# Attention scores in two matmul passes: split query and key operands packed across both partition halves

A Trainium2 kernel in raw Bass, reviewed for correctness before it was run.

## The reference

~~~python
import numpy as np
import jax
import jax.numpy as jnp
def _softmax(x, axis=-1):
    return jax.nn.softmax(x, axis=axis)
def _gelu(x):
    return jax.nn.gelu(x, approximate=True)
def _silu(x):
    return jax.nn.silu(x)
def _sigmoid(x):
    return jax.nn.sigmoid(x)
def _layernorm(x, axis=-1, eps=1e-05):
    m = jnp.mean(x, axis=axis, keepdims=True)
    v = jnp.var(x, axis=axis, keepdims=True)
    return (x - m) / jnp.sqrt(v + eps)
def _scatter_add(tgt, idx, src, axis=0):
    return tgt.at[idx].add(src)
def _segment_sum(src, seg, n):
    return jax.ops.segment_sum(src, seg, n)
kernel_name = 'mk_gnn_ffn_d1_gnn_r8_fc57de'
def setup_inputs(seed: int=0):
    np.random.seed(seed)
    _w = jnp.asarray
    def _rec_inputs():
        import jax
        import jax.numpy as jnp
        _gk = jax.random.key(seed)
        x = -0.0005963 + 1.001 * jax.random.normal(jax.random.fold_in(_gk, 1), (384, 1024), jnp.float32)
        _s = jax.random.randint(jax.random.fold_in(_gk, 2), (3072,), 0, 384, jnp.int32)
        _d = jax.random.randint(jax.random.fold_in(_gk, 3), (3072,), 0, 384, jnp.int32)
        _loop = jnp.arange(384, dtype=jnp.int32)
        src = jnp.concatenate([_s, _d, _loop])
        dst = jnp.concatenate([_d, _s, _loop])
        _o = jnp.argsort(dst, stable=True)
        src = src[_o]
        dst = dst[_o]
        edge_type_5 = jax.random.randint(jax.random.fold_in(_gk, 12), (6528,), 0, 5, jnp.int32)
        return (x, src, dst, edge_type_5)
    x, src, dst, edge_type_5 = _rec_inputs()
    def _L0_gnn_setup():
        import jax, jax.numpy as jnp
        import numpy as np
        N = 384
        E = 12288
        IN_F = 1024
        OUT_F = 1024
        H = 16
        D = OUT_F // H
        NUM_ETYPES = 4
        def _build_mask(edge_index, edge_type, edge_type_weights, dtype):
            src, dst = (edge_index[0], edge_index[1])
            w = jax.nn.softplus(edge_type_weights)
            mask = jnp.full((N, N), -jnp.inf, dtype=dtype)
            mask = mask.at[src, dst].set(w[edge_type - 1])
            diag = jnp.diagonal(mask)
            idx = jnp.arange(N)
            mask = mask.at[idx, idx].set(jnp.where(jnp.isneginf(diag), w[3], diag))
            return mask
        key = jax.random.key(seed)
        ks = jax.random.split(key, 20)
        p = lambda k, shape: jax.random.normal(k, shape, dtype=jnp.float32) * 0.02
        return {'x': jax.random.normal(ks[0], (N, IN_F), dtype=jnp.float32), 'edge_index': jax.random.randint(ks[1], (2, E), 0, N), 'edge_type': jax.random.randint(ks[2], (E,), 1, NUM_ETYPES + 1), 'edge_type_weights': jnp.ones((NUM_ETYPES,), jnp.float32) + 0.1 * jax.random.normal(ks[3], (NUM_ETYPES,), dtype=jnp.float32), 'wq': p(ks[4], (OUT_F, IN_F)), 'bq': p(ks[5], (OUT_F,)), 'wk': p(ks[6], (OUT_F, IN_F)), 'bk': p(ks[7], (OUT_F,)), 'wv': p(ks[8], (OUT_F, IN_F)), 'bv': p(ks[9], (OUT_F,)), 'wiq': p(ks[10], (OUT_F, OUT_F)), 'biq': p(ks[11], (OUT_F,)), 'wik': p(ks[12], (OUT_F, OUT_F)), 'bik': p(ks[13], (OUT_F,)), 'wiv': p(ks[14], (OUT_F, OUT_F)), 'biv': p(ks[15], (OUT_F,)), 'wo': p(ks[16], (OUT_F, OUT_F)), 'bo': p(ks[17], (OUT_F,))}
    _L0_gnn_all = _L0_gnn_setup()
    _L0_gnn_in = {k: v for k, v in _L0_gnn_all.items() if k in ('edge_type_weights', 'wq', 'bq', 'wk', 'bk', 'wv', 'bv', 'wiq', 'biq', 'wik', 'bik', 'wiv', 'biv', 'wo', 'bo')}
    del _L0_gnn_all
    def _L0_ffn_setup():
        import jax, jax.numpy as jnp
        import numpy as np
        QMAX = 127.0
        def _ste_round(v):
            return v + jax.lax.stop_gradient(jnp.round(v) - v)
        def _act_fake_quant(x, clip_factor):
            scale = jax.nn.sigmoid(clip_factor) * jnp.max(jnp.abs(x)) / QMAX
            return jnp.clip(_ste_round(x / scale), -QMAX - 1.0, QMAX) * scale
        def _weight_fake_quant(w):
            scale = jnp.max(jnp.abs(w), axis=1, keepdims=True) / QMAX
            return jnp.clip(_ste_round(w / scale), -QMAX - 1.0, QMAX) * scale
        key = jax.random.key(seed)
        k1, k2, k3, k4 = jax.random.split(key, 4)
        B, S, H, I = (8, 1024, 1024, 352)
        return {'x': jax.random.normal(k1, (B, S, H), dtype=jnp.float32), 'clip_x': jnp.full((1,), 4.0, dtype=jnp.float32), 'clip_down': jnp.full((1,), 4.0, dtype=jnp.float32), 'w_gate': jax.random.normal(k2, (I, H), dtype=jnp.float32) * 0.02, 'w_up': jax.random.normal(k3, (I, H), dtype=jnp.float32) * 0.02, 'w_down': jax.random.normal(k4, (H, I), dtype=jnp.float32) * 0.02}
    _L0_ffn_all = _L0_ffn_setup()
    _L0_ffn_in = {k: v for k, v in _L0_ffn_all.items() if k in ('clip_x', 'clip_down', 'w_gate', 'w_up', 'w_down')}
    del _L0_ffn_all
    return {'x': x, 'src': src, 'dst': dst, 'edge_type_5': edge_type_5, 'L0_gnn_edge_type_weights': _L0_gnn_in['edge_type_weights'], 'L0_gnn_wq': _L0_gnn_in['wq'], 'L0_gnn_bq': _L0_gnn_in['bq'], 'L0_gnn_wk': _L0_gnn_in['wk'], 'L0_gnn_bk': _L0_gnn_in['bk'], 'L0_gnn_wv': _L0_gnn_in['wv'], 'L0_gnn_bv': _L0_gnn_in['bv'], 'L0_gnn_wiq': _L0_gnn_in['wiq'], 'L0_gnn_biq': _L0_gnn_in['biq'], 'L0_gnn_wik': _L0_gnn_in['wik'], 'L0_gnn_bik': _L0_gnn_in['bik'], 'L0_gnn_wiv': _L0_gnn_in['wiv'], 'L0_gnn_biv': _L0_gnn_in['biv'], 'L0_gnn_wo': _L0_gnn_in['wo'], 'L0_gnn_bo': _L0_gnn_in['bo'], 'L0_ffn_clip_x': _L0_ffn_in['clip_x'], 'L0_ffn_clip_down': _L0_ffn_in['clip_down'], 'L0_ffn_w_gate': _L0_ffn_in['w_gate'], 'L0_ffn_w_up': _L0_ffn_in['w_up'], 'L0_ffn_w_down': _L0_ffn_in['w_down']}
def reference(x, src, dst, edge_type_5, L0_gnn_edge_type_weights, L0_gnn_wq, L0_gnn_bq, L0_gnn_wk, L0_gnn_bk, L0_gnn_wv, L0_gnn_bv, L0_gnn_wiq, L0_gnn_biq, L0_gnn_wik, L0_gnn_bik, L0_gnn_wiv, L0_gnn_biv, L0_gnn_wo, L0_gnn_bo, L0_ffn_clip_x, L0_ffn_clip_down, L0_ffn_w_gate, L0_ffn_w_up, L0_ffn_w_down):
    import jax
    import jax.numpy as jnp
    def _L0_gnn_ref(x, edge_index, edge_type, edge_type_weights, wq, bq, wk, bk, wv, bv, wiq, biq, wik, bik, wiv, biv, wo, bo):
        import jax, jax.numpy as jnp
        import numpy as np
        N = 384
        E = 12288
        IN_F = 1024
        OUT_F = 1024
        H = 16
        D = OUT_F // H
        NUM_ETYPES = 4
        def _build_mask(edge_index, edge_type, edge_type_weights, dtype):
            src, dst = (edge_index[0], edge_index[1])
            w = jax.nn.softplus(edge_type_weights)
            mask = jnp.full((N, N), -jnp.inf, dtype=dtype)
            mask = mask.at[src, dst].set(w[edge_type - 1])
            diag = jnp.diagonal(mask)
            idx = jnp.arange(N)
            mask = mask.at[idx, idx].set(jnp.where(jnp.isneginf(diag), w[3], diag))
            return mask
        q = x @ wq.T + bq
        k = x @ wk.T + bk
        v = x @ wv.T + bv
        q2 = (q @ wiq.T + biq).reshape(N, H, D).transpose(1, 0, 2)
        k2 = (k @ wik.T + bik).reshape(N, H, D).transpose(1, 0, 2)
        v2 = (v @ wiv.T + biv).reshape(N, H, D).transpose(1, 0, 2)
        mask = _build_mask(edge_index, edge_type, edge_type_weights, x.dtype)
        scale = 1.0 / np.sqrt(D).astype(np.float32)
        scores = jnp.einsum('hnd,hmd->hnm', q2, k2) * scale + mask[None]
        attn = jax.nn.softmax(scores, axis=-1)
        out = jnp.einsum('hnm,hmd->hnd', attn, v2)
        out = out.transpose(1, 0, 2).reshape(N, OUT_F)
        return out @ wo.T + bo
    def _L0_ffn_ref(x, clip_x, clip_down, w_gate, w_up, w_down):
        import jax, jax.numpy as jnp
        import numpy as np
        QMAX = 127.0
        def _ste_round(v):
            return v + jax.lax.stop_gradient(jnp.round(v) - v)
        def _act_fake_quant(x, clip_factor):
            scale = jax.nn.sigmoid(clip_factor) * jnp.max(jnp.abs(x)) / QMAX
            return jnp.clip(_ste_round(x / scale), -QMAX - 1.0, QMAX) * scale
        def _weight_fake_quant(w):
            scale = jnp.max(jnp.abs(w), axis=1, keepdims=True) / QMAX
            return jnp.clip(_ste_round(w / scale), -QMAX - 1.0, QMAX) * scale
        xq = _act_fake_quant(x, clip_x[0])
        gate = jnp.einsum('bsh,ih->bsi', xq, _weight_fake_quant(w_gate))
        up = jnp.einsum('bsh,ih->bsi', xq, _weight_fake_quant(w_up))
        h = _act_fake_quant(jax.nn.silu(gate) * up, clip_down[0])
        return jnp.einsum('bsi,hi->bsh', h, _weight_fake_quant(w_down))
    edge_index = jnp.stack([src, dst])
    x = x + _L0_gnn_ref(_layernorm(x, axis=-1), edge_index, edge_type_5, L0_gnn_edge_type_weights, L0_gnn_wq, L0_gnn_bq, L0_gnn_wk, L0_gnn_bk, L0_gnn_wv, L0_gnn_bv, L0_gnn_wiq, L0_gnn_biq, L0_gnn_wik, L0_gnn_bik, L0_gnn_wiv, L0_gnn_biv, L0_gnn_wo, L0_gnn_bo)
    x = x + _L0_ffn_ref(_layernorm(x, axis=-1)[None], L0_ffn_clip_x, L0_ffn_clip_down, L0_ffn_w_gate, L0_ffn_w_up, L0_ffn_w_down)[0]
    return x
_drawn_inputs = setup_inputs
def setup_inputs(seed=0):
    import zlib
    import numpy as np
    out = dict(_drawn_inputs(seed))
    spreads = {}
    factors = {'L0_gnn_edge_type_weights': 5.653,
     'L0_gnn_wq': 4.047,
     'L0_gnn_bq': 8.0,
     'L0_gnn_wk': 4.03,
     'L0_gnn_bk': 8.0,
     'L0_gnn_bv': 4.995,
     'L0_gnn_wiq': 4.0,
     'L0_gnn_biq': 8.0,
     'L0_gnn_wik': 4.014,
     'L0_gnn_bik': 8.0,
     'L0_gnn_biv': 3.63}
    for name, (base, spread) in spreads.items():
        noise = np.random.default_rng([zlib.crc32(name.encode()), seed]).standard_normal(out[name].shape)
        drawn = base * np.exp(spread * noise) if base else spread * noise
        out[name] = jnp.asarray(drawn.astype(out[name].dtype))
    for name, factor in factors.items():
        out[name] = (out[name] * factor).astype(out[name].dtype)
    return out
~~~

## The kernel before

This version passed the check below.

Parts that the change does not touch are left out, as marked.

~~~python
from contextlib import ExitStack
import concourse.bass as bass
from concourse import mybir
F32 = mybir.dt.float32
F32R = mybir.dt.float32r
BF16 = mybir.dt.bfloat16
F16 = mybir.dt.float16
I32 = mybir.dt.int32
ALU = mybir.AluOpType
ACT = mybir.ActivationFunctionType
X_AXIS = mybir.AxisListType.X
AXES = (X_AXIS, mybir.AxisListType.XY)
P = 128
N = 384
NT = N // P
C = 1024
KT = C // P
PAIRS = 8
D = 64
HC = C // 2
E = 6528
EPS = 7
EC = 8 * EPS
ONE_HOT = (7, 6)
I_F = 352
I_TILES = [(0, P), (P, P), (2 * P, I_F - 2 * P)]
IT = len(I_TILES)
RING = 4
STAGE = 2
CV, CIV, CQ, CK, CPAIR, CO = 0, 8, 16, 24, 32, 48
CHUNKS = 56
AHEAD = 2
MAGIC = 1.5 * 2.0 ** 23
NO_EDGE = -1e30
QMAX = 127.0
LN_EPS = 1e-5
SCALE = 1.0 / D ** 0.5
BIAS_V, BIAS_Q, BIAS_K, BIAS_IQ, BIAS_IK, BIAS_IV = (KT * i for i in range(6))
CODE_LOW = -108
def gnn_ffn(nc, x, weights, biases, bias_o, edge_cols, edge_rows, edge_w, clips,
            w_gate_up, w_down, key_rows, down_scale_row, out):
    with ExitStack() as ctx:
        def sb(name, shape, dt):
            return ctx.enter_context(nc.sbuf_tensor(name, shape, dt))
        def sem(name):
            return ctx.enter_context(nc.semaphore(name))
        X = sb("X", [P, NT, C], F32)
        XT = [sb(f"XT{i}", [P, KT, N], F32R) for i in range(2)]
        AT = [sb(f"AT{i}", [P, KT, N], F32R) for i in range(2)]
        QT = [sb(f"QT{i}", [P, KT, N], F32R) for i in range(2)]
        V2 = sb("V2", [P, NT, C], F32)
        stage = sb("stage", [P, STAGE, C], F32)
        ring = [sb(f"ring{i}", [P, RING, C], F32R) for i in range(2)]
        scratch = sb("scratch", [P, 3 * NT * N], F32)
        PT = [[sb(f"PT{h}{i}", [P, NT, N], F32R) for i in range(2)] for h in range(2)]
        QP = [[sb(f"QP{h}{i}", [P, N], F32R) for i in range(2)] for h in range(2)]
        KP = [sb(f"KP{i}", [P, N], F32R) for i in range(2)]
        VP = [sb(f"VP{i}", [P, NT, P], F32R) for i in range(2)]
        guT = sb("guT", [P, KT, 2 * I_F], BF16)
        wdT = sb("wdT", [P, IT, C], BF16)
        ident = sb("ident", [P, P], F32)
        wide = sb("wide", [P, 5 * P], BF16)
        tri = sb("tri", [P, P], BF16)
        iota = sb("iota", [P, N], F16)
        ones = sb("ones", [1, P], F32)
        bias = sb("bias", [P, 6 * KT], F32)
        edges = sb("edges", [P, 3, EC], I32)
        edge_row = sb("edge_row", [EC, 2, P], I32)
        key_row = sb("key_row", [EC, P], F32)
        ecol = sb("ecol", [P, 8, EC], F32)
        code_e = sb("code_e", [P, EC], I32)
        dup = sb("dup", [P, EC], F32)
        diag = sb("diag", [P, P], BF16)
        ew = sb("ew", [P, 8, 4], F32)
        clip = sb("clip", [P, 4, 2], F32)
        stats = sb("stats", [P, NT, 2, 6], F32)
        mv = sb("mv", [P, NT, 2], F32)
        rs = sb("rs", [P, 6, NT], F32)
        smx = sb("smx", [P, 4, 2 * NT], F32)
        wsc = sb("wsc", [P, 3, 2 * IT], F32)
        kinds = sb("kinds", [P, 4], F32)
# ... lines 82 to 85 left out
        PS = ctx.enter_context(nc.psum_tensor("PS", [P, 8, HC], F32))
        PROJ, TPOSE, SCORE, OUT = 0, 2, 4, 6
        ACC = 4
# ... lines 89 to 96 left out
        SM = [scratch[:, h * NT * N:(h + 1) * NT * N].rearrange("p (t n) -> p t n", t=NT) for h in range(2)]
# ... lines 98 to 110 left out
        WO, GATE, UP, DOWN, RED = (0, 4, 6), (0, 1, 2), (3, 6, 7), (0, 1, 2, 3, 6, 7), ((2, 3), (4, 5))
# ... lines 112 to 135 left out
        t_low = sem("t_low")
        proj_high = sem("proj_high")
        proj_low = sem("proj_low")
        acc_free = sem("acc_free")
        keys_made = sem("keys_made")
# ... lines 141 to 189 left out
        class Chain:
            def __init__(self, eng, s):
                self.eng, self.sem, self.n = eng, s, 0
            def link(self, ins):
                ins.then_inc(self.sem, 1)
                self.n = self.n + 1
# ... lines 196 to 265 left out
        def _(pool):
# ... lines 267 to 283 left out
            def low(c, slot):
                pool.wait_ge(w_high, c + 1)
                pool.tensor_tensor(ring[1][:, slot, :], stage[:, slot % STAGE, :],
                                   ring[0][:, slot, :].bitcast(F32), ALU.subtract).then_inc(w_low, 1)
            for c in range(CIV):
                low(c, c % RING)
# ... lines 290 to 292 left out
                if c >= 2:
                    m, hf = (c - 2) // 2, c % 2
                    cs = slice(hf * HC, (hf + 1) * HC)
                    pool.tensor_tensor(X[:, m, cs], X[:, m, cs], bo_bc[:, cs], ALU.add).then_inc(bo_added, 1)
            with pool.Fori(0, 6) as i:
                for j in range(4):
# ... lines 299 to 301 left out
            def spare_low(c):
                pool.wait_ge(w_high, c + 1)
                high, low_part = wo_chunk(c - CO)
                pool.tensor_tensor(low_part, stage[:, c % STAGE, :], high.bitcast(F32), ALU.subtract).then_inc(w_low, 1)
            def pair_v(u):
                pool.wait_ge(o_full, 2 * u + 1)
                pool.tensor_copy(VP[0][:, :, :], V2[:, :, bass.ds(u * P, P)]).then_inc(vp_high, 1)
                pool.wait_ge(vp_high, u + 1)
                pool.sem_inc(vp_seen, 1)
                pool.tensor_tensor(VP[1][:, :, :], V2[:, :, bass.ds(u * P, P)],
                                   VP[0][:, :, :].bitcast(F32), ALU.subtract).then_inc(vp_low, 1)
            pair_v(0)
            with pool.Fori(0, 3) as i:
# ... lines 315 to 324 left out
            for t in range(0, 2 * NT, 2):
                pool.wait_ge(d_scaled, t + 1)
                pool.tensor_tensor(X[:, t // 2, 0:HC], X[:, t // 2, 0:HC], V2[:, t // 2, 0:HC], ALU.add
                                   ).then_inc(y_out[0], 1)
        @block.scalar
        def _(act):
# ... lines 331 to 333 left out
            act.dma_start(edges[:, :, :], edge_cols).then_inc(edges_in, 16)
            act.dma_start(bias[:, :], biases).then_inc(small_in, 16)
            act.dma_start(ew[:, 0, :], edge_w.rearrange("(a n) -> a n", a=1).to_broadcast([P, 4])
                          ).then_inc(small_in, 16)
# ... lines 338 to 360 left out
            def early(dst, chunk0, bias0):
                with act.Fori(0, 2) as i:
                    for j in range(4):
                        high(2 * i + ((chunk0 + AHEAD + j) // 2), 4 * i + (chunk0 + AHEAD + j), (j + AHEAD) % RING)
                        act.wait_ge(w_used, 4 * i + (RING + chunk0 + j + 1))
                        act.activation(dst[0][:, bass.ds(4 * i + j, 1), :].rearrange("p k n -> p (k n)"),
                                       PS[:, PROJ + j % 2, 0:N], ACT.Identity,
                                       bias=bias[:, bass.ds(4 * i + (bias0 + j), 1)]).then_inc(proj_high, 1)
            act.wait_ge(small_in, 3 * 16)
            early(AT, CV, BIAS_V)
            act.wait_ge(bo_added, 2 * NT)
            with act.Fori(0, 2) as i:
                for j in range(4):
                    high(2 * i + ((CIV + AHEAD + j) // 2), 4 * i + (CIV + AHEAD + j), (j + AHEAD) % RING)
                    if j == 3:
                        act.wait_ge(w_used, 4 * i + (RING + CIV + 4))
                        for m in range(NT):
                            act.activation(V2[:, m, bass.ds(i * HC, HC)], PS[:, ACC + m, :], ACT.Copy
                                           ).then_inc(acc_free, 1)
                    act.wait_ge(ffn_full, 4 * i + (j + 1))
                    if j < IT:
                        i0, iw = I_TILES[j]
                        act.activation(guT[:, :, bass.ds(I_F * i + i0, iw)], gu_ps[:, :, 0:iw], ACT.Copy)
                    for t, (_, iw) in enumerate(I_TILES):
                        ins = act.activation(wdT[0:iw, t, bass.ds(4 * P * i + j * P, P)], dn_ps[0:iw, t, :], ACT.Copy)
                    ins.then_inc(ffn_evac, 1)
            chain.step(act.activation(ew[:, 1, :], ew[:, 0, :], ACT.Abs))
            chain.step(act.activation(ew[:, 2, :], ew[:, 1, :], ACT.Exp, scale=-1.0))
            act.activation(ew[:, 3, :], ew[:, 2, :], ACT.Ln, bias=1.0).then_inc(soft_in, 1)
            act.activation(clip[:, 1, :], clip[:, 0, :], ACT.Exp, scale=-1.0).then_inc(soft_in, 1)
            early(QT, CQ, BIAS_Q)
            early(AT, CK, BIAS_K)
            def q_high(t):
                act.wait_ge(w_used, 2 * t + (RING + CPAIR + 1))
                for h in range(2):
                    r = slice(h * D, h * D + D)
                    ins = act.activation(QP[h][0][r, :], PS[r, PROJ, 0:N], ACT.Identity,
                                         bias=bias[r, bass.ds(t + BIAS_IQ, 1)])
                ins.then_inc(proj_high, 1)
            def k_high(t):
                act.wait_ge(w_used, 2 * t + (RING + CPAIR + 2))
                act.activation(KP[0][:, :], PS[:, PROJ + 1, 0:N], ACT.Identity,
                               bias=bias[:, bass.ds(t + BIAS_IK, 1)]).then_inc(proj_high, 1)
            def exps(p, h):
                act.wait_ge(nb_ready, 2 * p + (h + 1))
                for m in range(NT):
                    ins = act.activation(SM[h][:, m, :], SM[h][:, m, :], ACT.Exp, scale=SCALE,
                                         bias=smx[:, 1, h * NT + m:h * NT + m + 1],
                                         accum_out=smx[:, 2, h * NT + m:h * NT + m + 1])
                ins.then_inc(exp_done, 1)
            def o_take(u, h):
                r = slice(h * D, h * D + D)
                act.wait_ge(o_full, 2 * u + (h + 2))
                act.activation(XT[0][r, bass.ds(u, 1), :].rearrange("p k n -> p (k n)"), PS[r, OUT + h, 0:N],
                               ACT.Identity, bias=bias[r, bass.ds(u + BIAS_IV, 1)]).then_inc(o_high, 1)
            def probs_high(u, first, last):
                for n in range(first, last):
                    t_take(6 * u + (8 + n), TPOSE + n % 2, PT[n // NT][0][:, n % NT, :])
            high(17, 34, 2)
            q_high(0)
            high(17, 35, 3)
            k_high(0)
            high(18, 36, 0)
            exps(0, 0)
            q_high(1)
            exps(0, 1)
            probs_high(0, 0, 2)
# ... lines 428 to 459 left out
            for m in range(NT):
                act.wait_ge(var_ready, NT + m + 1)
                act.activation(rs[:, 1, m:m + 1], rs[:, 0, m:m + 1], ACT.Sqrt).then_inc(root_ready, 1)
                act.activation(V2[:, m, :], X[:, m, :], ACT.Identity, bias=nmean[:, m:m + 1]).then_inc(centred, 1)
            chain.step(act.activation(rs[:, 4, :], kinds[:, 0:NT], ACT.Sigmoid))
            act.wait_ge(centred, NT)
# ... lines 466 to 473 left out
            act.wait_ge(scales_ready, 1)
            for i, (_, iw) in enumerate(I_TILES):
                act.wait_ge(gu_full, i + 1)
                act.activation(sig[0:iw, i, :], PS[0:iw, GATE[i], 0:N], ACT.Sigmoid,
                               scale=wsc[0:iw, 2, i:i + 1]).then_inc(sig_ready, 1)
            act.wait_ge(h_scale, 1)
            for i, (_, iw) in enumerate(I_TILES):
                act.activation(hid[0:iw, i, :], hid[0:iw, i, :], ACT.Copy,
                               scale=gmx[0:iw, 12:13]).then_inc(ht_ready, 1)
# ... lines 483 to 485 left out
        def _(pe):
# ... lines 487 to 490 left out
            for m in range(NT):
                pe.wait_ge(y_ready, m + 1)
                for k in range(KT):
                    ins = pe.transpose(PS[:, k, m * P:(m + 1) * P], V2[:, m, k * P:(k + 1) * P], ident[:, :])
                    if m == NT - 1:
                        ins.then_inc(t_full, 1)
            def passes(outs, lhs, rhs, start, stop):
                for n, (a, b) in enumerate(((0, 0), (0, 1), (1, 0))):
                    ins = pe.matmul(outs, lhs[a], rhs[b], start=start and n == 0, stop=stop and n == 2,
                                    skip_group_check=True)
                return ins
            def begin(c, a):
                pe.wait_ge(w_low, c + 1)
                if a is not None:
                    pe.wait_ge(proj_low, a + 1)
            def part(slot, bank, src, ks, after=None, turned=False):
                w = [ring[i][:, slot, :].rearrange("p (k o) -> p k o", k=KT) for i in range(2)]
                for k in ks:
                    if turned:
                        pe.wait_ge(t_low, k + 3)
                    ins = passes(PS[:, PROJ + bank, 0:N], [w[i][:, k, :] for i in range(2)],
                                 [src[i][:, k, :] for i in range(2)], k == 0, k == KT - 1)
                    if after and k < KT - 1:
# ... lines 514 to 525 left out
            def ffn_turn(i, j):
                pe.wait_ge(ffn_q, 4 * i + (j + 3))
                pe.wait_ge(ffn_evac, 4 * i + (j + 1))
                if j < IT:
                    iw = I_TILES[j][1]
                    for k in range(KT):
                        pe.transpose(gu_ps[:, k, 0:iw], gu_q[0:iw, k // 4, k % 4 * P:(k % 4 + 1) * P], wide[0:iw, 2 * P:2 * P + iw])
                for t, (i0, iw) in enumerate(I_TILES):
                    ins = pe.transpose(dn_ps[0:iw, t, :], dn_q[:, i0:i0 + iw], wide[:, 2 * P:3 * P])
                ins.then_inc(ffn_full, 1)
            with pe.Fori(0, 2) as i:
                for j in range(4):
                    pe.wait_ge(w_low, 4 * i + (CIV + j + 1))
                    pe.wait_ge(proj_low, 2 * j + 4)
                    w = [ring[s][:, j, :].rearrange("p (k o) -> p k o", k=2) for s in range(2)]
                    for k2 in range(2):
                        k = 2 * j + k2
                        for m in range(NT):
                            if k == 0:
                                pe.wait_ge(acc_free, NT * i + (m + 1))
                            ins = passes(PS[:, ACC + m, :], [AT[s][:, k, m * P:(m + 1) * P] for s in range(2)],
                                         [w[s][:, k2, :] for s in range(2)], k == 0, k == KT - 1)
                    ins.then_inc(w_used, 1)
# ... lines 549 to 551 left out
            for s in range(NT):
                pe.matmul(PS[:, ACC + s, 0:N], diag[:, :], wide[:, (2 - s) * P:(5 - s) * P], start=True, stop=False,
                          skip_group_check=True)
            def edge(e, slot):
                pe.wait_ge(oh_ready, e + 1)
                for s in range(NT):
                    ins = pe.matmul(PS[:, ACC + s, 0:N], onehot[:, slot, 0, s * P:(s + 1) * P],
                                    onehot[:, slot, 1, :], start=False, stop=False, skip_group_check=True)
                ins.then_inc(oh_used, 1)
            with pe.Fori(0, 2) as i:
                for j in range(4):
                    first = 2 * sum(ONE_HOT) * i + (sum(ONE_HOT) * (j // 2) + ONE_HOT[0] * (j % 2))
                    begin(4 * i + (CQ + j), 4 * i + (8 + j))
                    finish(part(j, j % 2, XT, range(KT), lambda k: edge(first + k, k) if k < ONE_HOT[j % 2] else None))
            for s in range(NT):
                ins = pe.matmul(PS[:, ACC + s, 0:N], wide[:, 0:P], wide[:, 0:N], start=False, stop=True,
                                skip_group_check=True)
            ins.then_inc(code_full, 1)
            with pe.Fori(0, 2) as i:
                for j in range(4):
                    project(4 * i + (CK + j), 4 * i + (16 + j), j, XT)
            pe.wait_ge(ffn_evac, 8 + 1)
            pe.transpose(PS[0:KT, TPOSE, 0:P], dsc[:, 1, :], ident[:, :]).then_inc(ds_turned, 1)
            def score(p, m):
                for h in range(2):
                    pe.wait_ge(s_free, 6 * p + (2 * m + h + 1))
                    passes(PS[:, SCORE + h, 0:N], [QP[h][s][:, m * P:(m + 1) * P] for s in range(2)],
                           [KP[s][:, :] for s in range(2)], True, True).then_inc(s_full, 1)
            def turn_probs(u, h, m):
                if m == 0:
                    pe.wait_ge(p_ready, 2 * u + (h + 1))
                pe.wait_ge(t_low, 6 * u + (8 + 3 * h + m + 1))
                for n in range(NT):
                    ins = pe.transpose(PS[:, TPOSE + (h * NT + m) % 2, n * P:(n + 1) * P],
                                       SM[h][:, n, m * P:(m + 1) * P], ident[:, :])
                ins.then_inc(t_full, 1)
            def weigh(u, h):
                pe.wait_ge(vp_low, u + 1)
                pe.wait_ge(t_low, 6 * u + (8 + 3 * h + 3 + 2))
                pe.wait_ge(o_low, 2 * u + (h + 1))
                for m in range(NT):
                    ins = passes(PS[:, OUT + h, 0:N], [VP[s][:, m, :] for s in range(2)],
                                 [PT[h][s][:, m, :] for s in range(2)], m == 0, m == NT - 1)
                ins.then_inc(o_full, 1)
            project(32, 24, 0, QT)
            project(33, 25, 1, AT)
            begin(34, 26)
            part(2, 0, QT, range(0, 4))
            pe.wait_ge(proj_low, 26 + 2)
            score(0, 0)
            part(2, 0, QT, range(4, 6))
            score(0, 1)
# ... lines 604 to 610 left out
            def pair(u, c0, slot0):
# ... lines 612 to 619 left out
                finish(part(slot0, 0, QT, range(6, 8)))
                pe.wait_ge(proj_low, a0 + 2)
                score(u + 1, 0)
                weigh(u, 0)
# ... lines 624 to 635 left out
            def output(m, hf, j):
# ... lines 637 to 640 left out
                for k2 in range(2):
                    k = 2 * j + k2
                    ins = passes(PS[:, WO[m] + hf, :], [XT[i][:, k, m * P:(m + 1) * P] for i in range(2)],
                                 [w[i][:, k2, :] for i in range(2)], k == 0, k == KT - 1)
                if j == 3:
                    ins.then_inc(wo_full, 1)
            pe.wait_ge(proj_low, 42)
            output(0, 0, 0)
            turn_probs(6, 0, 2)
# ... lines 650 to 674 left out
            def reduce_max(n):
# ... lines 676 to 680 left out
                pe.wait_ge(red_m, n + 1)
                pe.matmul(PS[:, all_rows, 0:1], ones[:, :], gmx[0:1, 8:9], start=True, stop=True).then_inc(red_b, 1)
            reduce_max(0)
            def turn_ints(k):
# ... lines 685 to 687 left out
                for k2 in range(2):
                    for m in range(NT):
                        cs = slice((k % 2 * 2 + k2) * P, (k % 2 * 2 + k2 + 1) * P)
                        ins = pe.transpose(xq_ps(k % 2)[:, k2, m * P:(m + 1) * P], xq[k // 2][:, m, cs],
                                           wide[:, 2 * P:3 * P])
                ins.then_inc(xqt_full, 1)
            for hf in range(2):
# ... lines 695 to 697 left out
                for g in range(2):
                    for i, (i0, iw) in enumerate(I_TILES):
                        for k in range(4 * hf, 4 * hf + 4):
                            ins = pe.matmul(PS[0:iw, (GATE, UP)[g][i], 0:N], guT[:, k, g * I_F + i0:g * I_F + i0 + iw],
                                            xqT[:, k, :], start=(k == 0), stop=(k == KT - 1), skip_group_check=True)
                        if hf == 1:
                            ins.then_inc(gu_full, 1)
            reduce_max(1)
            for t in range(2 * NT):
                m, hf = t // 2, t % 2
                for i, (_, iw) in enumerate(I_TILES):
                    if t == 0:
                        pe.wait_ge(hq_ready, i + 1)
# ... lines 711 to 714 left out
        def _(dve):
            chain = Chain(dve, dve_chain)
            dve.sem_inc(t_low, 2)
            dve.sem_inc(proj_low, 2)
            dve.sem_inc(acc_free, NT)
            dve.sem_inc(key_used, 2)
# ... lines 721 to 724 left out
            def moments(m):
                for g in range(2):
                    chain.link(dve.bn_stats(stats[:, m, g, :], X[:, m, g * HC:(g + 1) * HC]))
                chain.join()
                chain.step(dve.bn_aggr(mv[:, m, :], stats[:, m, :, :].rearrange("p a b -> p (a b)")))
                dve.tensor_scalar(rs[:, 0, m:m + 1], mv[:, m, 1:2], LN_EPS, None, ALU.add).then_inc(var_ready, 1)
            def norm(n, m):
                v, root, inv, two = (rs[:, c, m:m + 1] for c in range(4))
                dve.wait_ge(root_ready, NT * n + m + 1)
                chain.step(dve.reciprocal(inv, root))
                chain.step(dve.scalar_tensor_tensor(two, inv, v, root, ALU.mult, ALU.add))
                chain.step(dve.tensor_scalar(two, two, 0.5, None, ALU.mult))
                chain.step(dve.reciprocal(inv, two))
                dve.tensor_scalar(V2[:, m, :], X[:, m, :], mv[:, m, 0:1], inv,
                                  ALU.subtract, ALU.mult).then_inc(y_ready, 1)
            for m in range(NT):
                dve.wait_ge(x_in[m], 16)
# ... lines 742 to 746 left out
            dve.scalar_tensor_tensor(key_row[:, :], edge_row[:, 0, :], float(N), edge_row[:, 1, :],
                                     ALU.mult, ALU.add).then_inc(keys_made, 1)
            def t_rest(tau, bank, high, low):
                dve.wait_ge(t_high, tau + 1)
                dve.tensor_tensor(low, PS[:, bank, 0:N], high.bitcast(F32), ALU.subtract).then_inc(t_low, 1)
            for k in range(KT):
                t_rest(k, k, XT[0][:, k, :], XT[1][:, k, :])
            SRC, DST, KEY, TYP, NEG, VAL = range(6)
            chain.link(dve.tensor_copy(ecol[:, SRC, :], edges[:, 0, :]))
            chain.link(dve.tensor_copy(ecol[:, DST, :], edges[:, 1, :]))
            chain.step(dve.tensor_scalar(ecol[:, TYP, :], edges[:, 2, :], 4.0, -1.0, ALU.min, ALU.add))
            chain.link(dve.scalar_tensor_tensor(ecol[:, KEY, :], ecol[:, SRC, :], float(N), ecol[:, DST, :],
                                                ALU.mult, ALU.add))
            chain.step(dve.tensor_scalar(ecol[:, NEG, :], ecol[:, TYP, :], 0.0, 4.0, ALU.is_lt, ALU.mult))
            chain.step(dve.tensor_tensor(ecol[:, TYP, :], ecol[:, TYP, :], ecol[:, NEG, :], ALU.add))
            chain.step(dve.tensor_scalar(ecol[:, TYP, :], ecol[:, TYP, :], 0.25, 1.0, ALU.mult, ALU.add))
            dve.wait_ge(consts, 10)
            chain.step(dve.tensor_scalar(code_e[:, :], code_e[:, :], 23, None, ALU.logical_shift_left))
            chain.link(dve.tensor_tensor(ecol[:, VAL, :], ecol[:, TYP, :], code_e[:, :].bitcast(F32), ALU.mult))
            chain.link(dve.tensor_copy(iota[:, :], iota_i))
            chain.link(dve.memset(gmx[:, 4:4 + IT], 0.0))
            dve.tensor_scalar(diag[:, :], ident[:, :], 1.75 * 2.0 ** (CODE_LOW - 4), None,
                              ALU.mult).then_inc(diag_ready, 1)
            for h in range(2):
                r = slice((1 - h) * D, (1 - h) * D + D)
                for s in range(2):
                    chain.link(dve.memset(QP[h][s][r, :].bitcast(F32), 0.0))
            def tile_low(a, k, b, dst, col):
                dve.wait_ge(proj_high, a + 1)
                at_k = [dst[s][:, bass.ds(k, 1), :].rearrange("p k n -> p (k n)") for s in range(2)]
                dve.scalar_tensor_tensor(at_k[1], PS[:, PROJ + b, 0:N], bias[:, bass.ds(col, 1)],
                                         at_k[0].bitcast(F32), ALU.add, ALU.subtract).then_inc(proj_low, 1)
            dve.wait_ge(small_in, 3 * 16)
            def to_ints(both, turned):
                for src, _, sc, col in both:
                    chain.link(dve.tensor_reduce(sc[:, 0, col], src, AXES[len(src.shape) - 2], ALU.max, apply_absolute_value=True))
                chain.join()
                for _, _, sc, col in both:
                    chain.link(dve.tensor_scalar(sc[:, 1, col], sc[:, 0, col], 1.0 / QMAX, None, ALU.mult))
                chain.join()
                for _, _, sc, col in both:
                    chain.link(dve.reciprocal(sc[:, 2, col], sc[:, 1, col]))
                chain.join()
                for src, _, sc, col in both:
                    chain.link(dve.tensor_scalar(src, src, sc[:, 2, col], MAGIC, ALU.mult, ALU.add))
                chain.join()
                dve.wait_ge(ffn_evac, turned)
                for src, q, _, _ in both:
                    ins = dve.tensor_scalar(q, src, MAGIC, None, ALU.subtract)
                ins.then_inc(ffn_q, 1)
            def later_edge(s, b, n):
                dve.wait_ge(key_in[b], n)
                cols = bass.ds(s * EPS, EPS) if not isinstance(s, int) else slice(s * EPS, (s + 1) * EPS)
                dve.wait_ge(key_used, s + 2)
                chain.step(dve.tensor_tensor(same[:, :, :], key_bc[:, b, :, :],
# ... lines 802 to 806 left out
            def ffn_step(i, j):
                dve.wait_ge(ffn_in[j % 2], [64 * i + 32, 48 * i + 32, 64 * i + 64, 48 * i + 48][j])
                buf = 2 if (i, j) == (0, 1) else j % 2
                gu = [(gu_in[buf], gu_q, wsc, bass.ds(IT * i + j, 1))] if j < IT else []
                to_ints(gu + [(dn_in[buf], dn_q, dsc, bass.ds(4 * i + j, 1))], 4 * i + (j + 1))
            base = chain.n
            with dve.Fori(0, 3) as i:
# ... lines 814 to 824 left out
            dve.wait_ge(key_used, 8 + 2)
            chain.step(dve.tensor_scalar(dup[:, :], dup[:, :], -1.0, 1.0, ALU.mult, ALU.add))
            chain.step(dve.tensor_tensor(ecol[:, VAL, :], ecol[:, VAL, :], dup[:, :], ALU.mult))
            for s in range(2, 8):
                ffn_step(s // 4, s % 4)
            dve.wait_ge(ffn_full, 8)
            def one_hot(first, before, n):
                for s in range(n):
                    e = first + s
                    dve.wait_ge(oh_used, before + (min(s, ONE_HOT[1] - 1) + 1 + EPS))
                    dve.tensor_scalar(onehot[:, s, 0, :], iota[:, :], ecol[:, SRC, bass.ds(e, 1)],
                                      ecol[:, VAL, bass.ds(e, 1)], ALU.is_equal, ALU.mult)
                    dve.tensor_scalar(onehot[:, s, 1, :], iota[:, :], ecol[:, DST, bass.ds(e, 1)],
                                      None, ALU.is_equal).then_inc(oh_ready, 1)
            def q_tile(s, b):
                tile_low(s + 8, s, b, QT, s + BIAS_Q)
            ROUND = sum(ONE_HOT)
# ... lines 842 to 850 left out
            dve.wait_ge(soft_in, 2)
            chain.step(dve.scalar_tensor_tensor(ew[:, 4, :], ew[:, 0, :], 0.0, ew[:, 3, :], ALU.max, ALU.add))
            chain.step(dve.tensor_scalar(ew[:, 5, :], ew[:, 4, :], 1.0 / SCALE, None, ALU.mult))
            chain.step(dve.tensor_scalar(clip[:, 2, :], clip[:, 1, :], 1.0, None, ALU.add))
            chain.step(dve.reciprocal(clip[:, 3, :], clip[:, 2, :]))
            chain.step(dve.tensor_scalar(clip[:, 2, :], clip[:, 3, :], 1.0 / QMAX, None, ALU.mult))
            code = PS[:, ACC:ACC + NT, 0:N]
            dve.wait_ge(code_full, 1)
            kind = SM[0].bitcast(I32)
            chain.step(dve.tensor_scalar(kind, code.bitcast(I32), 21, 3, ALU.logical_shift_right, ALU.bitwise_and))
            chain.step(dve.tensor_scalar(mask, code, 0.0, NO_EDGE, ALU.is_equal, ALU.mult))
            base = chain.n
            with dve.Fori(0, 4) as w:
                chain.n = 2 * w + base
                tile_low(2 * w + 16, 2 * w, 0, AT, 2 * w + BIAS_K)
                chain.step(dve.tensor_scalar(SM[1], kind, kinds[:, bass.ds(w, 1)], ew[:, 5, bass.ds(w, 1)],
                                             ALU.is_equal, ALU.mult))
                tile_low(2 * w + 17, 2 * w + 1, 1, AT, 2 * w + (BIAS_K + 1))
                chain.step(dve.tensor_tensor(mask, mask, SM[1], ALU.add))
            chain.n = base + 8
            dve.wait_ge(ds_turned, 1)
            dve.tensor_copy(ds_row[:, :], PS[0:KT, TPOSE, 0:P]).then_inc(ds_made, 1)
            def q_low(t):
                dve.wait_ge(proj_high, 2 * t + 25)
                for h in range(2):
                    r = slice(h * D, h * D + D)
                    ins = dve.scalar_tensor_tensor(QP[h][1][r, :], PS[r, PROJ, 0:N], bias[r, bass.ds(t + BIAS_IQ, 1)],
                                                   QP[h][0][r, :].bitcast(F32), ALU.add, ALU.subtract)
                ins.then_inc(proj_low, 1)
            def k_low(t):
                dve.wait_ge(proj_high, 2 * t + 26)
                dve.scalar_tensor_tensor(KP[1][:, :], PS[:, PROJ + 1, 0:N], bias[:, bass.ds(t + BIAS_IK, 1)],
                                         KP[0][:, :].bitcast(F32), ALU.add, ALU.subtract).then_inc(proj_low, 1)
            def masked(p, m):
                for h in range(2):
                    dve.wait_ge(s_full, 6 * p + (2 * m + h + 1))
                    dve.sem_inc(s_seen, 1)
                    dve.tensor_tensor_reduce(SM[h][:, m, :], PS[:, SCORE + h, 0:N], mask[:, m, :], 1.0, -3e38,
                                             ALU.add, ALU.max, smx[:, 0, h * NT + m:h * NT + m + 1]
                                             ).then_inc(s_free, 1)
            def negate(p):
                dve.wait_ge(s_free, 6 * p + (6 + 2))
                for h in range(2):
                    hs = slice(h * NT, (h + 1) * NT)
                    dve.tensor_scalar(smx[:, 1, hs], smx[:, 0, hs], -SCALE, None, ALU.mult).then_inc(nb_ready, 1)
            def normalise(p, h):
                hs = slice(h * NT, (h + 1) * NT)
                dve.wait_ge(exp_done, 2 * p + (h + 1))
                chain.step(dve.reciprocal(smx[:, 3, hs], smx[:, 2, hs]))
                for m in range(NT):
                    ins = dve.tensor_scalar(SM[h][:, m, :], SM[h][:, m, :], smx[:, 3, h * NT + m:h * NT + m + 1],
                                            None, ALU.mult)
                ins.then_inc(p_ready, 1)
            def o_rest(u, h):
                r = slice(h * D, h * D + D)
                at_u = [XT[s][r, bass.ds(u, 1), :].rearrange("p k n -> p (k n)") for s in range(2)]
                dve.wait_ge(o_high, 2 * u + (h + 1))
                dve.scalar_tensor_tensor(at_u[1], PS[r, OUT + h, 0:N], bias[r, bass.ds(u + BIAS_IV, 1)],
                                         at_u[0].bitcast(F32), ALU.add, ALU.subtract).then_inc(o_low, 1)
            q_low(0)
            k_low(0)
# ... lines 912 to 922 left out
            k_low(1)
            def pair(u, proj=True):
                probs_low(u, 2, 6)
                masked(u + 1, 0)
# ... lines 927 to 955 left out
            for m in range(NT):
                mean, inv = mv[:, m, 0:1], rs[:, 2, m:m + 1]
                for hf in range(2):
                    t = 2 * m + hf
                    cs = slice(hf * HC, (hf + 1) * HC)
                    dve.wait_ge(wo_full, t + 1)
                    dve.sem_inc(s_seen, 1)
                    chain.step(dve.tensor_tensor_reduce(X[:, m, cs], PS[:, WO[m] + hf, :], X[:, m, cs], 1.0, -3e38,
                                                        ALU.add, ALU.max, most[:, t:t + 1]))
                    chain.link(dve.bn_stats(stats[:, m, hf, :], X[:, m, cs]))
                    if t < 2 * NT - 1:
                        chain.link(dve.tensor_reduce(least[:, t:t + 1], X[:, m, cs], X_AXIS, ALU.min))
                chain.join()
                chain.step(dve.bn_aggr(mv[:, m, :], stats[:, m, :, :].rearrange("p a b -> p (a b)")))
                dve.tensor_scalar(nmean[:, m:m + 1], mean, -1.0, None, ALU.mult)
                dve.tensor_scalar(rs[:, 0, m:m + 1], mv[:, m, 1:2], LN_EPS, None, ALU.add).then_inc(var_ready, 1)
                if m == NT - 1:
                    chain.step(dve.tensor_reduce(least[:, t:t + 1], X[:, m, cs], X_AXIS, ALU.min))
# ... lines 974 to 1017 left out
            for t in range(2 * NT):
# ... lines 1019 to 1021 left out
                if t % 2:
                    dve.wait_ge(d_scaled, t + 1)
                    dve.tensor_tensor(X[:, m, cs], X[:, m, cs], V2[:, m, cs], ALU.add).then_inc(y_out[1], 1)
NAMES = ["x", "weights", "biases", "bias_o", "edge_cols", "edge_rows", "edge_w", "clips",
         "w_gate_up", "w_down"]
# ... lines 1027 to 1053 left out
def kernel(**inputs):
# ... lines 1055 to 1059 left out
    args = [nc.dram_tensor(f"in_{n}", arrays[f"in_{n}"].shape, mybir.dt.from_np(arrays[f"in_{n}"].dtype),
                           kind="ExternalInput").ap() for n in NAMES]
    key_rows = nc.dram_tensor("key_rows", (EC, P), F32, kind="Internal").ap()
    down_scale_row = nc.dram_tensor("down_scale_row", (C,), F32, kind="Internal").ap()
    out = nc.dram_tensor("out", (N, C), F32, kind="ExternalOutput").ap()
# ... lines 1065 to 1068 left out
~~~

## The change

Each head's score product was built from three float32r passes over 128 rows, of which 64 were zeros. The change puts the low part of the query in the rows that held zeros, duplicates the high part of the key into both halves of `KH[h]`, and keeps the low part of the key in `KL[h]` with zeros opposite. `QP[h]` against `KH[h]` then gives high·high plus low·high, and `QP[h]` against `KL[h]` adds high·low. The same three terms come from two matmuls per score tile, in the same SBUF space.

~~~diff
--- before.py
+++ after.py
@@ -52,10 +52,12 @@
         stage = sb("stage", [P, STAGE, C], F32)
         ring = [sb(f"ring{i}", [P, RING, C], F32R) for i in range(2)]
         scratch = sb("scratch", [P, 3 * NT * N], F32)
         PT = [[sb(f"PT{h}{i}", [P, NT, N], F32R) for i in range(2)] for h in range(2)]
-        QP = [[sb(f"QP{h}{i}", [P, N], F32R) for i in range(2)] for h in range(2)]
-        KP = [sb(f"KP{i}", [P, N], F32R) for i in range(2)]
+        QP = [sb(f"QP{h}", [P, N], F32R) for h in range(2)]
+        KH = [sb(f"KH{h}", [P, N], F32R) for h in range(2)]
+        KL = [sb(f"KL{h}", [P, N], F32R) for h in range(2)]
+        ROWS = [slice(h * D, h * D + D) for h in range(2)]
         VP = [sb(f"VP{i}", [P, NT, P], F32R) for i in range(2)]
         guT = sb("guT", [P, KT, 2 * I_F], BF16)
         wdT = sb("wdT", [P, IT, C], BF16)
         ident = sb("ident", [P, P], F32)
@@ -391,17 +393,19 @@
             early(QT, CQ, BIAS_Q)
             early(AT, CK, BIAS_K)
             def q_high(t):
                 act.wait_ge(w_used, 2 * t + (RING + CPAIR + 1))
-                for h in range(2):
-                    r = slice(h * D, h * D + D)
-                    ins = act.activation(QP[h][0][r, :], PS[r, PROJ, 0:N], ACT.Identity,
+                for h, r in enumerate(ROWS):
+                    ins = act.activation(QP[h][r, :], PS[r, PROJ, 0:N], ACT.Identity,
                                          bias=bias[r, bass.ds(t + BIAS_IQ, 1)])
                 ins.then_inc(proj_high, 1)
             def k_high(t):
                 act.wait_ge(w_used, 2 * t + (RING + CPAIR + 2))
-                act.activation(KP[0][:, :], PS[:, PROJ + 1, 0:N], ACT.Identity,
-                               bias=bias[:, bass.ds(t + BIAS_IK, 1)]).then_inc(proj_high, 1)
+                for h, r in enumerate(ROWS):
+                    for to in (ROWS[1 - h], r):
+                        ins = act.activation(KH[h][to, :], PS[r, PROJ + 1, 0:N], ACT.Identity,
+                                             bias=bias[r, bass.ds(t + BIAS_IK, 1)])
+                ins.then_inc(proj_high, 1)
             def exps(p, h):
                 act.wait_ge(nb_ready, 2 * p + (h + 1))
                 for m in range(NT):
                     ins = act.activation(SM[h][:, m, :], SM[h][:, m, :], ACT.Exp, scale=SCALE,
@@ -574,10 +578,12 @@
             pe.transpose(PS[0:KT, TPOSE, 0:P], dsc[:, 1, :], ident[:, :]).then_inc(ds_turned, 1)
             def score(p, m):
                 for h in range(2):
                     pe.wait_ge(s_free, 6 * p + (2 * m + h + 1))
-                    passes(PS[:, SCORE + h, 0:N], [QP[h][s][:, m * P:(m + 1) * P] for s in range(2)],
-                           [KP[s][:, :] for s in range(2)], True, True).then_inc(s_full, 1)
+                    for k in (KH, KL):
+                        ins = pe.matmul(PS[:, SCORE + h, 0:N], QP[h][:, m * P:(m + 1) * P], k[h][:, :],
+                                        start=k is KH, stop=k is KL)
+                    ins.then_inc(s_full, 1)
             def turn_probs(u, h, m):
                 if m == 0:
                     pe.wait_ge(p_ready, 2 * u + (h + 1))
                 pe.wait_ge(t_low, 6 * u + (8 + 3 * h + m + 1))
@@ -767,11 +773,9 @@
             chain.link(dve.memset(gmx[:, 4:4 + IT], 0.0))
             dve.tensor_scalar(diag[:, :], ident[:, :], 1.75 * 2.0 ** (CODE_LOW - 4), None,
                               ALU.mult).then_inc(diag_ready, 1)
             for h in range(2):
-                r = slice((1 - h) * D, (1 - h) * D + D)
-                for s in range(2):
-                    chain.link(dve.memset(QP[h][s][r, :].bitcast(F32), 0.0))
+                chain.link(dve.memset(KL[h][ROWS[1 - h], :].bitcast(F32), 0.0))
             def tile_low(a, k, b, dst, col):
                 dve.wait_ge(proj_high, a + 1)
                 at_k = [dst[s][:, bass.ds(k, 1), :].rearrange("p k n -> p (k n)") for s in range(2)]
                 dve.scalar_tensor_tensor(at_k[1], PS[:, PROJ + b, 0:N], bias[:, bass.ds(col, 1)],
@@ -871,17 +875,19 @@
             dve.wait_ge(ds_turned, 1)
             dve.tensor_copy(ds_row[:, :], PS[0:KT, TPOSE, 0:P]).then_inc(ds_made, 1)
             def q_low(t):
                 dve.wait_ge(proj_high, 2 * t + 25)
-                for h in range(2):
-                    r = slice(h * D, h * D + D)
-                    ins = dve.scalar_tensor_tensor(QP[h][1][r, :], PS[r, PROJ, 0:N], bias[r, bass.ds(t + BIAS_IQ, 1)],
-                                                   QP[h][0][r, :].bitcast(F32), ALU.add, ALU.subtract)
+                for h, r in enumerate(ROWS):
+                    ins = dve.scalar_tensor_tensor(QP[h][ROWS[1 - h], :], PS[r, PROJ, 0:N],
+                                                   bias[r, bass.ds(t + BIAS_IQ, 1)],
+                                                   QP[h][r, :].bitcast(F32), ALU.add, ALU.subtract)
                 ins.then_inc(proj_low, 1)
             def k_low(t):
                 dve.wait_ge(proj_high, 2 * t + 26)
-                dve.scalar_tensor_tensor(KP[1][:, :], PS[:, PROJ + 1, 0:N], bias[:, bass.ds(t + BIAS_IK, 1)],
-                                         KP[0][:, :].bitcast(F32), ALU.add, ALU.subtract).then_inc(proj_low, 1)
+                for h, r in enumerate(ROWS):
+                    ins = dve.scalar_tensor_tensor(KL[h][r, :], PS[r, PROJ + 1, 0:N], bias[r, bass.ds(t + BIAS_IK, 1)],
+                                                   KH[h][r, :].bitcast(F32), ALU.add, ALU.subtract)
+                ins.then_inc(proj_low, 1)
             def masked(p, m):
                 for h in range(2):
                     dve.wait_ge(s_full, 6 * p + (2 * m + h + 1))
                     dve.sem_inc(s_seen, 1)
~~~

## The check

The check is the build for the chip, then a run in the instruction-level simulator with its race detector on. The run must end, and the outputs must be finite and agree with the reference within bounds. The ways it can end:

A. it passes
B. a data race: two accesses to the same memory (SBUF, PSUM or DRAM) that nothing orders, a PSUM bank conflict among them
C. a semaphore race: a wait that different increments can meet, or an increment or clear that is not ordered with a wait and can change what the wait sees
D. deadlock or hang: instructions wait on each other for ever, whether the build finds the cycle, the simulator stops, or the run times out
E. NaN or inf turns up in an output or on the way
F. wrong values: finite, but they differ from the reference by more than the check allows
G. a read of memory that was never written or still holds another tile's data, or an access out of bounds
H. the build refuses the kernel: no space, an operand or instruction that the hardware rules do not allow, or a check of the builder such as low-precision accumulation
I. the chip stops the program with an error

## The review, before the run

**Algebra.**
- For h=0, `QP[0]` rows 0–63 hold q_high and rows 64–127 hold q_low.
- `KH[0]` holds k_high of head 0 in both halves: `for to in (ROWS[1 - h], r)` writes twice from the same `PS[r, PROJ + 1, 0:N]` with the same `bias[r, ...]`. Row 64+d therefore matches dimension d of q_low.
- `KL[0]` holds k_low in rows 0–63 and zeros in rows 64–127.
- The sum is qh·kh + ql·kh + qh·kl, the old three terms. h=1 mirrors it. Only the summation order differs.

**Initialisation.** `QP[h]` is filled by `q_high` on `r` and `q_low` on `ROWS[1 - h]`. `KH[h]` is filled by two activations. `KL[h]` gets its zeros from the DVE memset and the rest from `k_low`. `k_low` never writes the zeroed rows, so they survive all eight pairs.

**Ready counts.**
- `k_high` now issues four activations but increments `proj_high` once, on the last. ACT is in order, and the old `q_high` already signalled two activations this way.
- `q_low` and `k_low` likewise increment `proj_low` once each.
- Before pair 0, `proj_low` is 2+24=26. `q_low(0)` makes 27 and `k_low(0)` makes 28, which PE awaits with `pe.wait_ge(proj_low, 26 + 2)`.
- `s_full` still rises once per head and tile.

**Reuse between pairs.**
- `q_high(1)` follows `exps(0, 0)` in ACT order. That waits on `nb_ready`, hence `negate(0)`, hence `s_free` at 8, so all six score tiles of pair 0 have been read.
- `q_low` follows `q_high` through `proj_high`.
- `k_high` keeps its old `w_used` wait. `KH` and `KL` have the lifetimes of `KP[0]` and `KP[1]`.
- `q_high` and `q_low` write disjoint partitions of the now shared `QP[h]`. `q_low` starts only after `proj_high`.

**PSUM banks.** ACT reads `PROJ + 1` four times, and DVE reads it only after the last. PE returns to the bank after `proj_low`. The score banks keep their `s_free` wait.

**Memset order.** The `KL` memset is a chain link on DVE, joined long before the first `k_low`, whose increment releases PE. The chain drops from four links to two here. `chain.n` is counted in Python and the visible loops start from `base = chain.n`, so waits follow.

**Partition offsets.**
- ACT reads partitions 0–63 and writes 64–127, or the reverse. Starts are 0 or 64, dim 0 steps one row, and input and bias share a start.
- In `q_low` the PSUM input, the bias pointer and `QP[h][r, :]` all start at `r`; only the output moves.
- The Trainium skill's "VectorE: DVE Perf Modes" page restricts SBUF inputs that start in different places, pointer scalar included. An output elsewhere is not in that rule.

**Space and dtype.** Six [P, N] tensors become six. Operands stay F32R, and a zero memset through `bitcast(F32)` was already used on a matmul operand.

**Least trusted place.** `score` drops `skip_group_check=True` while a `PROJ` group may be open: `part(2, 0, QT, range(0, 4))` precedes `score(0, 0)`. The score pair is a complete group in banks 4 or 5: `KH` starts it, `KL` stops it, with nothing between on PE. By the skill's "PSUM — Partial Sum Buffer" page, a start clears only its own bank and quadrants, so `PROJ` in banks 0–1 is untouched. Earlier users of banks 4–5 closed their groups: the V projection at `k == KT - 1`, the edge code with `stop=True` before `code_full`. A check kept per zero region finds nothing open. A stricter, global check would refuse it, but PE transposes already run inside open groups in `ffn_turn`.

A smaller risk is an unseen line still naming `KP` or `QP[h][s]`; every visible use was converted.

Chances: A 87%, B 3%, C 1%, D 1%, E 1%, F 2%, G 1%, H 4%, I 0%.

Forecast: A

## The result

The version passed the check.

## Which parts matter

Each of these was run through the same check:

- the change without its part at lines 771 to 773 (from `r = slice((1 - h) * D, (1 - h) * D + D)`) of the kernel before: was refused by the build ("IndexError: too many indices for AP: access pattern is 1-dimensional, but 2 were indexed /   line 1073, in kernel: gnn_ffn(nc, *args, key_rows, down_scale_row, out) /   line 720, in gnn_ffn: @block.vector")

## Why

The version passed the build, the run, the race detector and the value check. What follows reads the reasons from the code.

**The product.** With h=0, `QP[0]` holds the high query in rows 0–63 and the low query in rows 64–127. `KH[0]` holds head 0's high key in both halves, and `KL[0]` holds the low key in rows 0–63 and zeros opposite. The two matmuls sum to qh·kh + ql·kh + qh·kl, the three terms of the old `passes`. h=1 is the mirror image. Had `k_high` written only `r`, the other half of `KH[h]` would have stayed unwritten and met the low query (not run).

**The zero rows.** The low query now faces `KL[h][ROWS[1 - h], :]`. One memset per head clears those rows, and `k_low` writes only `KL[h][r, :]`, so one clearing lasts for all pairs. Without any memset these rows would never be written, and the simulator would hold NaN there (not run).

**The run with a part left out.** Keeping the old memset lines stopped the build with "IndexError: too many indices for AP: access pattern is 1-dimensional, but 2 were indexed". `QP[h]` is now a tensor and not a list, so `QP[h][s]` indexes rows and `[r, :]` then has one index too many. That run shows that the old lines cannot stand beside the new declaration. It never reached the simulator, so it says nothing about the values of the zero rows.

**Signals.** `k_high` issues four activations and signals `proj_high` on the last, as `q_high` did and still does with two. Both low functions wait on that semaphore before reading the high parts, and each signals `proj_low` once, so `pe.wait_ge(proj_low, 26 + 2)` still means one query and one key. An increment on each head's instruction would have raised the count early and let PE read an unfinished operand (not run).

**Reuse.** In ACT's order `exps(0, 0)` stands before `q_high(1)`. It waits for `nb_ready`, which `negate(0)` raises after `dve.wait_ge(s_free, 6 * p + (6 + 2))`, that is 8. By then the six score tiles of pair 0 have been read out of PSUM, so PE is done with `QP`. The query's two halves now share a tensor, but ACT and DVE write disjoint rows of it, and `q_low` follows `q_high`.

**Partitions.** In `q_low` the PSUM input, the bias and `QP[h][r, :]` start at the same partition; only the output lies in the other half. In `k_high` the input and bias start together and only the output may move. The build and the simulator took both.

**The group flags.** `start=k is KH, stop=k is KL` makes a complete group in bank 4 or 5. `score(0, 0)` runs after `part(2, 0, QT, range(0, 4))` has left a sum open in bank 0, and the start touches another bank. On a chip, setting start on both matmuls would have dropped the first two terms (not run).

**Not settled.** The check accepted the score matmuls without `skip_group_check=True`. The open projection sums carry that flag, so the pass does not tell whether the checker counts them as open. The low terms are small beside qh·kh, and the check's bounds are not shown, so the pass alone does not prove each low term right. The hidden middle of `pair` was judged only by the run.

## On a chip

By the Trainium skill's "VectorE: DVE Perf Modes" page, the hang condition concerns two SBUF tensor inputs that start in different quadrants; the shifted output in `q_low` does not create that, and `k_high` runs on the Scalar engine, so the changed instructions give no reason to expect it. Whether the chip's float32r rounding of the high parts matches the simulator's, on which the split into high and low rests, is shown by nothing here.

## The review in hindsight

The forecast was right. The step that decided it was writing out which rows of `QP`, `KH` and `KL` face each other. That gave the same three terms and showed that `k_low` leaves the cleared rows alone. Counting `proj_low` to 28 and tracing `q_high(1)` back to `s_free` at 8 closed the ordering for the first use and for the first reuse of `QP`.

One argument was weaker than it sounded. Against a stricter group check, the review offered that "PE transposes already run inside open groups in `ffn_turn`". The printed text defines `ffn_turn` but shows no call to it. The stronger point was already there: the score pair starts and stops in its own bank with nothing between on PE.

## What to carry to other kernels

When zero padding in a matmul operand is replaced by data, list for both operands what each row range holds, and check that every row that must now be zero is cleared before its first read and not overwritten with data afterwards. When a list of tensors becomes one tensor, find every remaining use with the old number of indices; in the run with a part left out, one such use stopped the build. When one producer becomes several instructions, a single increment on the last keeps the consumers' counts true where one compute engine completes them in order; check that order first, and do not carry this over to DMAs.
